# A change to a kernel

A Trainium2 kernel in raw Bass. Each change is traced through the code before it is run; then its result is given, and at the end why.

## The inputs

From the reference program:

~~~python
kernel_name = 'mk_cond_resid_d2_seqx_r2_80887e'
_drawn_inputs = setup_inputs
def setup_inputs(seed: int=0):
    np.random.seed(seed)
    _w = jnp.asarray
    def _rec_inputs():
        import jax
        import jax.numpy as jnp
        _rk = jax.random.key(seed)
        x = 0.5 + 0.2887 * jax.random.normal(jax.random.fold_in(_rk, 1), (2, 2048, 512), jnp.float32)
        _lenS = 2048 - jax.random.randint(jax.random.fold_in(_rk, 7), (2,), 0, max(1, 2048 // 4) + 1, jnp.int32)
        _lenS2 = 2048 - jax.random.randint(jax.random.fold_in(_rk, 8), (2,), 0, max(1, 2048 // 4) + 1, jnp.int32)
        condB_zX = jax.random.uniform(jax.random.fold_in(_rk, 11), (2,), jnp.float32, 0.0, 0.983423)
        condB_zY = jax.random.uniform(jax.random.fold_in(_rk, 12), (2,), jnp.float32, 0.0, 0.979075)
        condB_zR = jax.random.uniform(jax.random.fold_in(_rk, 13), (2,), jnp.float32, 0.0, 0.9968)
        itok_B_0_2 = jax.random.randint(jax.random.fold_in(_rk, 14), (2,), 0, 3, jnp.int32)
        return (x, condB_zX, condB_zY, condB_zR, itok_B_0_2)
    x, condB_zX, condB_zY, condB_zR, itok_B_0_2 = _rec_inputs()
    def _L0_cond_setup():
        import jax, jax.numpy as jnp
        import numpy as np
        key = jax.random.key(seed)
        k1, k2, k3, k4 = jax.random.split(key, 4)
        B, H, W = (64, 512, 512)
        return {'y': jax.random.uniform(k1, (B, H, W), dtype=jnp.float32), 'zX': jax.random.uniform(k2, (B, 1), dtype=jnp.float32), 'zY': jax.random.uniform(k3, (B, 1), dtype=jnp.float32), 'zR': jax.random.uniform(k4, (B, 1), dtype=jnp.float32), 'dx': 1, 'dy': 1}
    _L0_cond_all = _L0_cond_setup()
    _L0_cond_in = {k: v for k, v in _L0_cond_all.items() if k in ()}
    del _L0_cond_all
    def _L1_cond_setup():
        import jax, jax.numpy as jnp
        import numpy as np
        NEG_INF = -1e+30
        key = jax.random.key(seed)
        k1, k2, k3, k4, k5 = jax.random.split(key, 5)
        B, S, D, A = (16, 512, 512, 128)
        hidden = jax.random.normal(k1, (B, S, D), dtype=jnp.float32)
        W1 = jax.random.normal(k2, (D, A), dtype=jnp.float32) / np.sqrt(D)
        b1 = jax.random.normal(k3, (A,), dtype=jnp.float32) * 0.01
        v = jax.random.normal(k4, (A,), dtype=jnp.float32) / np.sqrt(A)
        prompt_type_ids = jax.random.randint(k5, (B,), 0, 3, dtype=jnp.int32)
        return {'hidden': hidden, 'W1': W1, 'b1': b1, 'v': v, 'prompt_type_ids': prompt_type_ids}
    _L1_cond_all = _L1_cond_setup()
    _L1_cond_in = {k: v for k, v in _L1_cond_all.items() if k in ('W1', 'b1', 'v')}
    del _L1_cond_all
    return {'x': x, 'condB_zX': condB_zX, 'condB_zY': condB_zY, 'condB_zR': condB_zR, 'itok_B_0_2': itok_B_0_2, 'L1_cond_W1': _L1_cond_in['W1'], 'L1_cond_b1': _L1_cond_in['b1'], 'L1_cond_v': _L1_cond_in['v']}
def setup_inputs(seed=0):
    import zlib
    import numpy as np
    out = dict(_drawn_inputs(seed))
    spreads = {}
    factors = {}
    for name, (base, spread) in spreads.items():
        noise = np.random.default_rng([zlib.crc32(name.encode()), seed]).standard_normal(out[name].shape)
        drawn = base * np.exp(spread * noise) if base else spread * noise
        out[name] = jnp.asarray(drawn.astype(out[name].dtype))
    for name, factor in factors.items():
        out[name] = (out[name] * factor).astype(out[name].dtype)
    return out
~~~

## The kernel

This version passes the check below. Parts that the changes do not touch are left out, as marked.

~~~python
from contextlib import ExitStack
import concourse.bass as bass
from concourse import mybir
NB = 2
S = 2048
D = 512
A = 128
P = 128
DC = D // P
R = P - 2
KG = 8
GB = 4
FULL = 2 * KG
REST = S - FULL * R
HALF = P // 2
PAIRS = NB * KG + 1
LAST = NB * FULL
TILES = LAST + 1
# ... lines 19 to 21 left out
XS = 4
OS = 6
SINGLE = 28
WHOLE = 5
# ... lines 26 to 28 left out
FIRST = 1
ASIDE = (3,) + tuple(range(5, 17))
def build(nc, x, zX, zY, zR, itok, W1, b1, v, out):
# ... lines 32 to 34 left out
    with ctx:
        def sb(name, shape, dt=f32):
            return ctx.enter_context(nc.sbuf_tensor(name, shape, dt))
        def pb(name, shape):
            return ctx.enter_context(nc.psum_tensor(name, shape, f32))
        def sem(name):
            return ctx.enter_context(nc.semaphore(name))
        X1 = sb("X1", [P, TILES, D])
        xin3 = sb("xin3", [P, XS * 2 * 3 * D])
        x3 = xin3[:, :].rearrange("p (s h q d) -> p s h q d", s=XS, h=2, q=3)
        xin = x3[:, :, :, 1, :]
# ... lines 46 to 52 left out
        M4 = sb("M4", [P, 2, GB, P])
        Mz = sb("Mz", [P, P])
        ident = sb("ident", [P, P])
        offd = sb("offd", [P, P])
        tri = sb("tri", [P, 3, P])
        maskT = sb("maskT", [P, 2, P])
        triC = sb("triC", [P, 2, P])
        onesC = sb("onesC", [P, 3, P])
        scl = sb("scl", [P, 2])
        nscl = sb("nscl", [P, 2])
        bia = sb("bia", [P, 2])
        W1s = sb("W1s", [P, DC, A])
        vb = sb("vb", [A, 2])
        zrow = sb("zrow", [1, 3, NB])
# ... lines 67 to 72 stand in the diff
        cnti = sb("cnti", [P, FULL + 2], i32)
        cnt = sb("cnt", [P, FULL + 2])
        e = sb("e", [P, TILES])
        sc = sb("sc", [P, LAST])
        cs = sb("cs", [P, NB, FULL + 1])
# ... lines 78 to 101 left out
        xps = pb("xps", [P, 2, D])
        tps = pb("tps", [P, 2, D])
        U = pb("U", [P, 2, D])
        hps = pb("hps", [P, D])
        sps = pb("sps", [P, D])
# ... lines 107 to 122 stand in the diff
        s_tok = sem("s_tok")
        s_set = sem("s_set")
        s_z = sem("s_z")
        s_zlast = sem("s_zlast")
        s_cz2 = sem("s_cz2")
        s_one = sem("s_one")
        s_con = sem("s_con")
# ... lines 130 to 132 left out
        s_msk = sem("s_msk")
        s_pool = sem("s_pool")
        s_tri = sem("s_tri")
        s_vabs = sem("s_vabs")
        s_v1 = sem("s_v1")
        s_ty = sem("s_ty")
        s_bia = sem("s_bia")
        s_fast = sem("s_fast")
# ... lines 141 to 154 left out
        s_ev = sem("s_ev")
        s_T = sem("s_T")
# ... lines 157 to 169 left out
        s_f = sem("s_f")
        s_c = sem("s_c")
# ... lines 172 to 188 left out
        def turned_as(i):
            return (i + FIRST) % 2 if i < 2 else i
# ... lines 191 to 194 left out
        def place(i):
            k, b = divmod(i, GB)
            return b // 2, R * (2 * k + b % 2)
# ... lines 198 to 201 left out
        def carried(j):
            i = in_order(j)
            n, r = place(i)
            if r == R * (FULL - 1):
                return HALF * n, LAST
            return 0, i + 1 if i % 2 == 0 else i + GB - 1
        def aside(p):
            return sum(q <= p for q in ASIDE)
# ... lines 210 to 224 stand in the diff
            return 16 * sum(1 for j in range(TILES) if j // 2 % 3 == q and (j >= SINGLE or j % 2 == 0)) + (16 if LAST // 2 % 3 == q else 0)
        @block.sync
        def _(sp):
            def load(p):
                to, done = xin[:, p % XS, :, :], s_x[p % XS]
                if p >= XS:
                    q = p - XS
                    sp.wait_ge(s_lr, q + 1)
                    if q in ASIDE:
                        sp.wait_ge(s_ux, aside(q))
                        sp.wait_ge(s_ud, aside(q))
                    else:
                        sp.wait_ge(s_sq, inside(q))
                        sp.wait_ge(s_A, inside(q))
                if p == PAIRS - 1:
                    load_last()
                    return
                if p >= WHOLE:
                    n, r = place(2 * p)
# ... lines 244 to 257 stand in the diff
                for n in range(NB):
                    at = HALF * n
                    for q in range(3):
                        up = REST + 1 if q < 2 else REST
                        sp.dma_start(to[at:at + up, q, :], x[n, S - REST - 2 + q:S - REST - 2 + q + up, :]).then_inc(done, 16)
                    sp.dma_start(to[at + REST:at + REST + 1, 2, :], x[n, S - 2:S - 1, :]).then_inc(done, 16)
            def load_near():
                p = 3
                n, r = place(2 * p)
                for q in (0, 2):
                    rows_of_two = bass.AP(tensor=x.tensor, offset=(n * S + r - 2 + q) * D, ap=[[D, P], [R * D, 2], [1, D]])
                    sp.dma_start(x3[:, p, :, q, :], rows_of_two).then_inc(s_near, 16)
# ... lines 270 to 274 left out
            def store_single(j):
                src, done = outs[:, j % OS, :], s_store[j // 2 % 3]
# ... lines 277 to 292 left out
            for k in range(KG):
                j = GB * (k - 1)
                for h in range(2):
                    p = 2 * k + 2 * XS - 1 + h
                    if p < PAIRS:
                        load(p)
                    if k >= 1:
                        store(j + 2 * h)
            for j in range(SINGLE, TILES):
                store_single(j)
# ... lines 303 to 312 stand in the diff
            act.wait_ge(s_one, 1)
            nc.scalar.activation(spare[:, :], one[:, :], ACT.Exp)
# ... lines 315 to 320 stand in the diff
                for h in range(w):
                    x_there(act, p, h)
                if p >= 3:
                    act.wait_ge(s_ev, p - 2)
                nc.scalar.activation(sq[:, p % 3, 0:w, :], xin[:, p % XS, 0:w, :], ACT.Square).then_inc(s_sq, 1)
            def factor_of_x(p):
# ... lines 327 to 329 left out
                act.wait_ge(s_ev, gone(p))
# ... lines 331 to 334 left out
                nc.scalar.activation(home(p)[:, 0:w, :], xin[:, p % XS, 0:w, :], ACT.Identity,
                                     bias=cdia[:, n:n + 1], scale=nzR[:, n:n + 1]).then_inc(s_u, 1)
            def keep_x1T(i):
                k = i // GB
                b = i - GB * k
                act.wait_ge(s_T, turned_as(i) + 1)
                if k >= 2:
                    act.wait_ge(s_h, k)
                nc.scalar.activation(x1T[:, k % 2, :, b * P:(b + 1) * P],
                                     tps[:, i % 2, :].rearrange("p (c t) -> p c t", c=DC), ACT.Copy).then_inc(s_xT, 1)
            def tanh(k):
                act.wait_ge(s_h, k + 2)
                if k >= 1:
                    act.wait_ge(s_s, k)
                if k == 0:
                    act.wait_ge(s_vb, 1)
                nc.scalar.activation(hT[:, :], hps[:, :], ACT.Tanh, bias=vb[:, 1:2]).then_inc(s_hT, 1)
            def tanh_last():
                act.wait_ge(s_hz, 1)
                nc.scalar.activation(hTz[:, :], xps[:, 0, 0:P], ACT.Tanh, bias=vb[:, 1:2]).then_inc(s_hzT, 1)
            def exp(k):
                i = GB * k
                act.wait_ge(s_s, k + 1)
                if k == 0:
                    act.wait_ge(s_bia, 2)
                nc.scalar.activation(e[:, i:i + GB], hps[:, 0:GB], ACT.Exp,
                                     bias=bia[:, 0:1], scale=scl[:, 0:1]).then_inc(s_e, 1)
            def keep_scores(k):
                i = GB * k
                act.wait_ge(s_s, k + 1)
                nc.scalar.activation(sc[:, i:i + GB], hps[:, 0:GB], ACT.Copy).then_inc(s_sc, 1)
            def exp_last():
                act.wait_ge(s_s, KG + 1)
                nc.scalar.activation(e[:, LAST:TILES], sps[:, LAST:TILES], ACT.Exp,
                                     bias=bia[:, 1:2], scale=scl[:, 1:2]).then_inc(s_e, 1)
            def weights(k, which=range(GB)):
                act.wait_ge(s_e, k + 1)
                if k >= 2:
                    act.wait_ge(s_U, GB * (k - 1))
                if k == 0:
                    act.wait_ge(s_msk, 2)
                for m in which:
                    i = in_order(GB * k + m)
                    nc.scalar.activation(M4[:, k % 2, i - GB * k, :], maskT[:, 0, :], ACT.Copy, scale=e[:, i:i + 1]).then_inc(s_M, 1)
            def weights_last():
                act.wait_ge(s_e, KG + 1)
# ... lines 381 to 388 stand in the diff
                                         scale=cnt[:, 2 * k + h:2 * k + h + 1]).then_inc(s_lc, 1)
            def carry(j):
                at, to = carried(j)
                act.wait_ge(s_U, j + 1)
                act.wait_ge(s_T, to + 1)
                nc.scalar.activation(X1[at:at + 1, to, :], bank(j)[0:1, :], ACT.Copy).then_inc(s_cz, 1)
            def carry_last():
                at, to = carried(LAST - 1)
                act.wait_ge(s_U, LAST)
                act.wait_ge(s_T, to + 1)
                for cols in HALVES:
                    nc.scalar.activation(X1[at:at + 1, to, cols], bank(LAST - 1)[0:1, cols], ACT.Copy).then_inc(s_cy, 1)
            def columns():
                act.wait_ge(s_col, 1)
                nc.scalar.activation(vb[:, :], col, ACT.Copy).then_inc(s_vb, 1)
# ... lines 404 to 409 stand in the diff
                for n in range(NB):
                    half = slice(HALF * n, HALF * (n + 1))
                    nc.scalar.activation(z[half, :, 2:3], each[half, :, n:n + 1], ACT.Copy).then_inc(s_zlast, 1)
            def halves_taken():
                act.wait_ge(s_zlast, 2)
                to = cdia[:, 2:3]
                nc.scalar.activation(nzR[:, 2:3], z[:, 2, 2:3], ACT.Copy, scale=-1.0).then_inc(s_cz2, 1)
                nc.scalar.activation(to, z[:, 0, 2:3], ACT.Identity, bias=one[:, 0:1], scale=-2.0).then_inc(s_cz2, 1)
                act.wait_ge(s_cz2, 2)
                nc.scalar.activation(spare[:, :], z[:, 1, 2:3], ACT.Identity, bias=to, scale=-2.0).then_inc(s_cz2, 1)
                act.wait_ge(s_cz2, 3)
                nc.scalar.activation(to, z[:, 2, 2:3], ACT.Identity, bias=spare[:, 0:1], scale=1.0).then_inc(s_cz2, 1)
            def biases():
                act.wait_ge(s_v1, 1)
                act.wait_ge(s_nscl, 1)
                for q in range(2):
# ... lines 426 to 445 stand in the diff
                    for i in group(k + 1)[0:2]:
# ... lines 447 to 482 stand in the diff
                    carry(j + 3)
                    weights(k, (3,))
            weights_last()
            keep_scores(KG - 1)
            for j in range(GB * (KG - 1), LAST - 1):
# ... lines 488 to 490 left out
            act.dma_start(out[1, S - REST:S, :], outs[HALF + 1:HALF + REST + 1, LAST % OS, :]).then_inc(s_store[LAST // 2 % 3], 16)
            act.wait_ge(s_fast, 1)
            short = act.value_load(fasti[0:1, 0:1])
            with act.If(short == 0):
                for n in range(NB):
# ... lines 496 to 502 left out
                    for c in range(DC):
# ... lines 504 to 508 left out
                        at = HALF * n + 1
# ... lines 510 to 514 left out
        def _(pool):
            seq = [0]
            def link(ins):
                seq[0] += 1
                ins.then_inc(s_pool, 1)
                pool.wait_ge(s_pool, seq[0])
# ... lines 521 to 526 left out
            def left_right(p):
                w = len(tiles_of(p))
                src, to = xin[:, p % XS, 0:w, :], lr[:, p % 3, 0:w, :]
                for h in range(w):
                    x_there(pool, p, h)
                if p >= 3:
                    pool.wait_ge(s_ev, p - 2)
                pool.tensor_tensor(to[:, :, 0:D:D - 1], src[:, :, 1:D - 1:D - 3], src[:, :, 1:D - 1:D - 3], ALU.add)
                pool.tensor_tensor(to[:, :, 1:D - 1], src[:, :, 0:D - 2], src[:, :, 2:D], ALU.add).then_inc(s_lr, 1)
            def above_below(p):
                w = len(tiles_of(p))
                if p < WHOLE:
                    pool.wait_ge(s_near, 32)
                else:
                    x_there(pool, p, 0)
                pool.wait_ge(s_ev, p - 2)
                pool.tensor_tensor(sq[:, p % 3, 0:w, :], x3[:, p % XS, 0:w, 0, :], x3[:, p % XS, 0:w, 2, :], ALU.add).then_inc(s_ud, 1)
            def local(p):
                left_right(p)
                if p in ASIDE:
# ... lines 547 to 553 stand in the diff
            link(pool.memset(scl[0:1, 0:1], 0.0))
            link(pool.iota(cnti[:, 0:FULL], pattern=[[R, FULL]], base=0, channel_multiplier=1))
            link(pool.iota(cnti[:, FULL:FULL + 2], pattern=[[-HALF, 2]], base=FULL * R, channel_multiplier=1))
            pool.nop().then_inc(s_pat, 1)
# ... lines 558 to 561 left out
            for side in (1, -1):
                link(pool.affine_select(out=offd[:, :], in_=offd[:, :], compare_op=ALU.not_equal, fill=1.0, base=side,
                                        pattern=[[-1, P]], channel_multiplier=1))
            pool.nop().then_inc(s_con, 1)
            pool.wait_ge(s_set, 3)
# ... lines 567 to 599 stand in the diff
        def _(dve):
            vec = nc.vector
            def chain(s):
                seq = [0]
                def link(ins):
                    seq[0] += 1
                    ins.then_inc(s, 1)
                    dve.wait_ge(s, seq[0])
                return link
            link = chain(s_dve)
            glink = [chain(s) for s in s_dg]
            def settings():
# ... lines 612 to 622 left out
                vec.nop().then_inc(s_scl, 1)
                for q, (a, b) in enumerate(((1, P), (1, HALF), (HALF + 1, P))):
                    link(vec.tensor_copy(onesC[:, q, a:b], scl[:, 0:1].to_broadcast([P, b - a])))
# ... lines 626 to 641 stand in the diff
                    dve.wait_ge(s_in, 1)
                    dve.wait_ge(s_two, 1)
                    vec.scalar_tensor_tensor(out=xps[:, h, :], in0=sq[:, 0, h, :], scalar=nzR[:, 0:1], in1=xps[:, h, :],
                                             op0=ALU.mult, op1=ALU.add).then_inc(s_part, 1)
                    dve.wait_ge(s_part, 1)
                    dve.wait_ge(s_sum, 1)
                    vec.scalar_tensor_tensor(out=X1[:, h, :], in0=lr[:, 0, h, :], scalar=z[:, 0, 0:1], in1=xps[:, h, :],
                                             op0=ALU.mult, op1=ALU.add).then_inc(s_done, 1)
            def evict(p):
# ... lines 651 to 672 left out
            def decision():
                dve.wait_ge(s_v1, 1)
                dve.wait_ge(s_ty, 1)
                vec.tensor_copy(tf[:, :], tall).then_inc(s_tok, 1)
                link(vec.tensor_scalar(f[:, 0:1], tall[:, 0:1], 0.0, None, ALU.is_equal))
                link(vec.tensor_scalar(f[:, 1:2], tall[:, 1:2], 0.0, f[:, 0:1], ALU.is_equal, ALU.mult))
                vec.tensor_scalar(fasti[:, :], total, V_MAX, f[:, 1:2], ALU.is_le, ALU.mult).then_inc(s_fast, 1)
            def types():
# ... lines 681 to 684 left out
                link(vec.tensor_scalar(t[:, 2, :], t[:, 2, :], -1.0, 1.0, ALU.mult, ALU.add))
                for k, flag in enumerate((1, 0, 2)):
                    link(vec.tensor_scalar(allow[:, k, :], t[:, flag, :], -1.0, 1.0, ALU.mult, ALU.add))
                link(vec.tensor_scalar(pen[:, :, :], allow[:, :, :], BIG, -BIG, ALU.mult, ALU.add))
                link(vec.tensor_tensor(cslope[:, :], t[:, 0, :], t[:, 1, :], ALU.subtract))
# ... lines 690 to 700 stand in the diff
                    dve.wait_ge(s_L, KG)
                    count = cnt[:, 2 * k:2 * k + 2].rearrange("p (o h) -> p o h", o=1).to_broadcast([P, NB, 2])
                    vec.tensor_tensor(sps[:, LN + i:LN + i + GB].rearrange("p (n h) -> p n h", n=NB),
                                      sps[:, LC + i:LC + i + GB].rearrange("p (n h) -> p n h", n=NB), count, ALU.mult).then_inc(s_lc, 2)
                dve.wait_ge(s_lc, 2 * k + 2)
                vec.reciprocal(fac[:, i:i + GB], sps[:, LN + i:LN + i + GB]).then_inc(s_f, 1)
            def factors_last():
                dve.wait_ge(s_Lz, 1)
                vec.tensor_tensor(sps[:, LN + LAST:LN + TILES], sps[:, LC + LAST:LC + TILES], cnt[:, FULL:FULL + 1], ALU.mult).then_inc(s_lc, 1)
                dve.wait_ge(s_lc, 2 * KG + 1)
                vec.reciprocal(fac[:, LAST:TILES], sps[:, LN + LAST:LN + TILES]).then_inc(s_f, 1)
            def output(j):
# ... lines 713 to 721 left out
                vec.scalar_tensor_tensor(out=outs[:, j % OS, :], in0=bank(j), scalar=fac[:, i:i + 1], in1=X1[:, i, :],
                                         op0=ALU.mult, op1=ALU.add).then_inc(s_o, 1)
            def output_last():
                to = outs[:, LAST % OS, :]
                dve.wait_ge(s_f, KG + 1)
                dve.wait_ge(s_store[LAST // 2 % 3], 16 * (LAST // OS))
                for h, cols in enumerate(HALVES):
                    dve.wait_ge(s_Uy, h + 1)
                    vec.scalar_tensor_tensor(out=to[:, cols], in0=tps[:, h, 0:D // 2], scalar=fac[:, LAST:TILES], in1=X1[:, LAST, cols],
                                             op0=ALU.mult, op1=ALU.add).then_inc(s_o, 1)
            def middle(j):
# ... lines 733 to 738 stand in the diff
                for j in range(GB * (KG - 1), LAST):
                    output(j)
# ... lines 741 to 770 stand in the diff
                def turned(to, full, rest):
                    for h in range(2):
                        lk(vec.transpose(tb[:, :, :], full(h)))
                        for q in range(4):
                            a, b = (1 if q == 0 else 0), (31 if q == 3 else 32)
                            for c in range(4):
                                at = R * h + 32 * q + a - 1
# ... lines 778 to 786 left out
                col = sc[:, :].rearrange("p (k b) -> p k b", b=GB)
# ... lines 788 to 821 left out
                unit = one[:, 0:1].to_broadcast([P, S])
# ... lines 823 to 831 left out
                for c in range(DC):
# ... lines 833 to 856 left out
                    lk(vec.transpose(tbm[:, 0:HALF], mF[:, FULL * R:FULL * R + HALF]))
                    for q in range(4):
                        for b in range(2):
                            at = HALF * n + 32 * b
                            lk(vec.tensor_copy(natm[at:at + 32, 32 * q:32 * q + 32], tbm[32 * q:32 * q + 32, 32 * b:32 * b + 32]))
                    half = slice(HALF * n, HALF * (n + 1))
# ... lines 863 to 877 stand in the diff
            def stencil_first():
                pe.wait_ge(s_tri, 1)
                for h, s_done in ((FIRST, s_A0), (1 - FIRST, s_A)):
                    x_there(pe, 0, h)
                    mm(xps[:, h, :], tri[:, 0, :], xin[:, 0, h, :], start=True, stop=True).then_inc(s_done, 1)
            def stencil(p):
                n = kind(p)
                pe.wait_ge(s_tri, max(n + 1, 2))
                if gone(p) >= 1:
                    pe.wait_ge(s_ev, gone(p))
                for h, i in enumerate(tiles_of(p)):
                    x_there(pe, p, h)
                    last = mm(home(p)[:, h, :], tri[:, n, :], xin[:, p % XS, h, :], start=True, stop=True)
                last.then_inc(s_A, 1)
            def turn(i):
                if i == FIRST:
                    pe.wait_ge(s_ev0, 1)
                else:
# ... lines 896 to 903 stand in the diff
            def w1_product(k, part=slice(0, GB * P)):
                pe.wait_ge(s_xT, GB * k + part.stop // P)
                if k >= 1:
                    pe.wait_ge(s_sc, k)
                else:
                    pe.wait_ge(s_w, 16)
                for c in range(DC):
                    last = mm(hps[:, part], W1s[:, c, :], x1T[:, k % 2, c, part], start=(c == 0), stop=(c == DC - 1))
                last.then_inc(s_h, 1)
            def w1_last():
                pe.wait_ge(s_xT, TILES)
                pe.wait_ge(s_ev, PAIRS)
                for c in range(DC):
                    last = mm(xps[:, 0, 0:P], W1s[:, c, :], x1T[:, KG % 2, c, 0:P], start=(c == 0), stop=(c == DC - 1))
                last.then_inc(s_hz, 1)
            def scores(k):
                pe.wait_ge(s_hT, k + 1)
                for b in range(GB):
                    last = mm(hps[:, b:b + 1], hT[:, b * P:(b + 1) * P], vb[:, 0:1], start=True, stop=True)
                last.then_inc(s_s, 1)
            def scores_last():
                pe.wait_ge(s_hzT, 1)
                pe.wait_ge(s_f, KG - 1)
                pe.wait_ge(s_fast, 1)
                mm(sps[:, LAST:TILES], hTz[:, :], vb[:, 0:1], start=True, stop=True).then_inc(s_s, 1)
            def lengths(k):
                i = GB * k
                to = sps[:, LC + i:LC + i + GB]
                pe.wait_ge(s_e, KG + 1 if k == KG - 1 else k + 1)
                pe.wait_ge(s_cs, 2 * k + 2)
                if k >= 1:
                    pe.wait_ge(s_f, k)
                else:
                    pe.wait_ge(s_msk, 2)
                    pe.wait_ge(s_bia, 2)
                if k == TYPES:
                    pe.wait_ge(s_tf, 1)
                    mm(tall, unit, tfrow[:, :], start=True, stop=True).then_inc(s_ty, 1)
                mm(to, triC[:, 0, :], e[:, i:i + GB], start=True, stop=False)
                mm(to, onesC[:, 0, :], cs[:, :, 2 * k:2 * k + 2], start=False, stop=True).then_inc(s_L, 1)
            def lengths_last():
                to = sps[:, LC + LAST:LC + TILES]
                pe.wait_ge(s_cs, 2 * KG + 1)
                pe.wait_ge(s_f, KG)
                mm(to, triC[:, 1, :], e[:, LAST:TILES], start=True, stop=False)
                mm(to, onesC[:, 1, :], cs[:, 0, FULL:FULL + 1], start=False, stop=False)
                mm(to, onesC[:, 2, :], cs[:, 1, FULL:FULL + 1], start=False, stop=True).then_inc(s_Lz, 1)
            def pooled(j):
                i, k = in_order(j), j // GB
                pe.wait_ge(s_M, j + 1)
                if j >= 2:
# ... lines 955 to 960 stand in the diff
            def pooled_last():
                pe.wait_ge(s_M, TILES)
                pe.wait_ge(s_cz, LAST - 1)
                for h, cols in enumerate(HALVES):
                    pe.wait_ge(s_cy, h + 1)
                    mm(tps[:, h, 0:D // 2], Mz[:, :], X1[:, LAST, cols], start=True, stop=True).then_inc(s_Uy, 1)
            def warm(*widths):
                for w in widths:
# ... lines 969 to 1021 stand in the diff
            pooled_last()
_INS = ["x", "condB_zX", "condB_zY", "condB_zR", "itok_B_0_2", "L1_cond_W1", "L1_cond_b1", "L1_cond_v"]
# ... lines 1024 to 1037 left out
~~~

## The check

Each version is built for the chip and then run in the instruction-level simulator with its race detector on. The run must end, and the outputs must be finite and agree with the reference within bounds. A version can fail by a data race, a semaphore race, a deadlock, NaN or inf, wrong values, a read of memory that it has not written, or a refusal by the build. The simulator fills memory that was never written with NaN and refuses most reads of bytes that still belong to an earlier tile. The race detector takes semaphore waits and drains, with what follows from them, as order. Queue order serves between TensorE's matmuls and transposes, except in the row-tile case below; on another engine it does not order a compute instruction's write after an earlier compute instruction's read, whatever the distance. It also counts as data races, when nothing orders them, two engines on one PSUM bank and 32-partition quadrant, reads included; two matmuls from different row tiles of one tiling mode into one bank and quadrant; and two Pool instructions in which different Q7 cores both read or both write the same 16 partitions, the cores being counted from each operand's start partition. A wait on an engine's compute instruction covers its earlier compute instructions. Most reads of SBUF or PSUM bytes last written under another tensor's name are refused, padding included.

## Change 1, to the kernel above

~~~diff
--- before.py
+++ after.py
@@ -67,6 +67,7 @@
         vabs = sb("vabs", [A, 1])
         z = sb("z", [P, 3, 3])
         cdia = sb("cdia", [P, 3])
+        off = sb("off", [P, 2])
         nzR = sb("nzR", [P, 3])
         one = sb("one", [P, 1])
         spare = sb("spare", [P, 1])
@@ -107,16 +108,19 @@
         LC, LN = 64, 128
         unit = hTz[0:1, :]
         rows = M4[0:1, 1, 0:2, :]
-        minus = M4[0:1, 1, 2, :]
-        zall, col = sps[:, 256:262], tps[:, 0, 0:2]
-        dia = sps[:, 268:270]
+        zall, col = sps[:, 256:262], sps[:, 268:270]
         total, tall = sps[:, 264:265], sps[:, 265:267]
         s_x = [[sem(f"s_x_slot{k}_{h}") for h in range(2)] for k in range(XS)]
         s_small = sem("s_small")
+        s_edge = sem("s_edge")
         s_ti = sem("s_ti")
         s_w = sem("s_w")
         s_rows = sem("s_rows")
         s_zall = sem("s_zall")
+        s_off = sem("s_off")
+        s_dia = sem("s_dia")
+        s_sel = sem("s_sel")
+        s_mk = sem("s_mk")
         s_col = sem("s_col")
         s_vb = sem("s_vb")
         s_tf = sem("s_tf")
@@ -210,15 +214,15 @@
         def inside(p):
             return p + 1 - aside(p)
         def home(p):
-            return U if p in (1, 3) else xps
+            return U if p in (1, 3, 5) else xps
         def gone(p):
-            return {1: 0, 2: 1, 3: 2, 4: 3}.get(p, p)
+            return {1: 0, 2: 1, 3: 2, 4: 3, 5: 4, 6: 5}.get(p, p)
         def loads_of(p, h):
             if p == PAIRS - 1:
                 return 8 if h == 0 else 0
-            if p >= WHOLE:
+            if p >= NB:
                 return 1 if h == 0 else 0
-            return 3 if p < NB and h == 0 else 1
+            return 1
         def loaded(p, h):
             return 16 * sum(loads_of(q, h) for q in range(p % XS, p + 1, XS))
         def stored(q):
@@ -244,14 +248,15 @@
                     rows_of_three = bass.AP(tensor=x.tensor, offset=(n * S + r - 2) * D, ap=[[D, P], [R * D, 2], [1, 3 * D]])
                     sp.dma_start(x3[:, p % XS, :, :, :].rearrange("p h q d -> p h (q d)"), rows_of_three).then_inc(done[0], 16)
                     return
+                if p >= NB:
+                    n, r = place(2 * p)
+                    rows_of_one = bass.AP(tensor=x.tensor, offset=(n * S + r - 1) * D, ap=[[D, P], [R * D, 2], [1, D]])
+                    sp.dma_start(to, rows_of_one).then_inc(done[0], 16)
+                    return
                 for h in (FIRST, 1 - FIRST):
                     n, r = place(2 * p + h)
-                    if r == 0:
-                        sp.dma_start(to[2:P, h, :], x[n, 1:P - 1, :]).then_inc(done[h], 16)
-                        sp.dma_start(to[0:1, h, :], x[n, 1:2, :]).then_inc(done[h], 16)
-                        sp.dma_start(to[1:2, h, :], x[n, 0:1, :]).then_inc(done[h], 16)
-                    else:
-                        sp.dma_start(to[:, h, :], x[n, r - 1:r - 1 + P, :]).then_inc(done[h], 16)
+                    up = 2 if r == 0 else 0
+                    sp.dma_start(to[up:P, h, :], x[n, r - 1 + up:r - 1 + P, :]).then_inc(done[h], 16)
             def load_last():
                 done = s_x[(PAIRS - 1) % XS][0]
                 to = x3[:, (PAIRS - 1) % XS, 0, :, :]
@@ -303,10 +308,15 @@
             for q in range(OS // 2):
                 sp.wait_ge(s_store[q], stored(q))
         def x_there(eng, p, h):
-            eng.wait_ge(s_x[p % XS][h], loaded(p, h))
+            if loads_of(p, h) > 0:
+                eng.wait_ge(s_x[p % XS][h], loaded(p, h))
+            if p < NB and h == 0:
+                eng.wait_ge(s_edge, 32)
         @block.scalar
         def _(act):
             act.dma_start(zrow[:, 0, :], zX.rearrange("(o n) -> o n", o=1)).then_inc(s_small, 16)
+            for at, row in ((0, 1), (1, 0)):
+                act.dma_start(xin[at:at + 1, 0:NB, 0, :], x[:, row:row + 1, :].rearrange("n o d -> o n d")).then_inc(s_edge, 16)
             act.dma_start(rows[:, 0, :], v.rearrange("(o a) -> o a", o=1)).then_inc(s_rows, 16)
             act.dma_start(rows[:, 1, :], b1.rearrange("(o a) -> o a", o=1)).then_inc(s_rows, 16)
             act.dma_start(ti[:, :], itok.rearrange("(o n) -> o n", o=1)).then_inc(s_ti, 16)
@@ -315,6 +325,9 @@
             def squared_first():
                 for h, s_done in ((FIRST, s_sq0), (1 - FIRST, s_sq)):
                     x_there(act, 0, h)
+                    if h != FIRST:
+                        act.wait_ge(s_off, 1)
+                        nc.scalar.activation(cdia[:, 0:2], off[:, :], ACT.Identity, bias=one[:, 0:1]).then_inc(s_dia, 1)
                     nc.scalar.activation(sq[:, 0, h, :], xin[:, 0, h, :], ACT.Square).then_inc(s_done, 1)
             def squared(p):
                 w = len(tiles_of(p))
@@ -381,8 +394,6 @@
                 nc.scalar.activation(Mz[:, :], maskT[:, 1, :], ACT.Copy, scale=e[:, LAST:TILES]).then_inc(s_M, 1)
             def counted(k):
                 act.wait_ge(s_L, k + 1)
-                if k == 0:
-                    act.wait_ge(s_msk, 2)
                 for h in range(2):
                     i = GB * k + h
                     nc.scalar.activation(sps[:, LN + i:LN + i + 3:2], sps[:, LC + i:LC + i + 3:2], ACT.Copy,
@@ -404,6 +415,23 @@
                 nc.scalar.activation(vabs[:, :], col[:, 0:1], ACT.Abs).then_inc(s_vabs, 1)
                 act.wait_ge(s_ti, 16)
                 nc.scalar.activation(tfrow[:, :], ti[:, :], ACT.Copy).then_inc(s_tf, 1)
+            def masks():
+                act.wait_ge(s_sel, 1)
+                other = maskT[0:HALF, 1, HALF:P]
+                nc.scalar.activation(other, other, ACT.Copy, scale=0.0).then_inc(s_mk, 1)
+                act.wait_ge(s_mk, 1)
+                nc.scalar.activation(triC[:, :, :], maskT[:, :, :], ACT.Copy).then_inc(s_mk, 1)
+                act.wait_ge(s_mk, 2)
+                for to in (triC[0:1, :, 1:P], triC[HALF:HALF + 1, 1, HALF + 1:P]):
+                    nc.scalar.activation(to, to, ACT.Copy, scale=0.0).then_inc(s_mk, 1)
+                nc.scalar.activation(maskT[:, 0, 0:1], scl[:, 0:1], ACT.Copy).then_inc(s_mk, 1)
+                act.wait_ge(s_mk, 5)
+                nc.scalar.activation(maskT[0:1, 0, 0:1], one[0:1, 0:1], ACT.Copy).then_inc(s_msk, 1)
+            def first_carries():
+                for n in range(NB):
+                    i = 2 * n
+                    act.wait_ge(s_T, turned_as(i) + 1)
+                    nc.scalar.activation(X1[0:1, i, :], one[0:1, 0:1].to_broadcast([1, D]), ACT.Copy, scale=0.0).then_inc(s_c, 1)
             def halves():
                 act.wait_ge(s_tri, 2)
                 each = zall.rearrange("p (q n) -> p q n", n=NB)
@@ -426,20 +454,30 @@
                     nc.scalar.activation(bia[:, q:q + 1], total, ACT.Copy, scale=nscl[:, q:q + 1]).then_inc(s_bia, 1)
             squared_first()
             squared(1)
-            columns()
             halves()
             squared(2)
+            masks()
             for i in (FIRST, 1 - FIRST):
                 keep_x1T(i)
             factor_of_x(3)
             for i in (2, 3):
                 keep_x1T(i)
+            columns()
+            squared(4)
             act.wait_ge(s_scl, 1)
             nc.scalar.activation(nscl[:, :], scl[:, :], ACT.Copy, scale=-1.0).then_inc(s_nscl, 1)
+            for i in (4, 5):
+                keep_x1T(i)
             biases()
-            halves_taken()
-            squared(4)
-            for k in range(KG):
+            factor_of_x(5)
+            tanh(0)
+            for i in (6, 7):
+                keep_x1T(i)
+            exp(0)
+            keep_scores(0)
+            weights(0)
+            first_carries()
+            for k in range(1, KG):
                 j = GB * (k - 1)
                 tanh(k)
                 if k + 1 < KG:
@@ -447,36 +485,29 @@
                         keep_x1T(i)
                 else:
                     keep_x1T(LAST)
-                if k >= 1:
-                    carry(j)
-                    if k == KG - 1:
-                        tanh_last()
-                    carry(j + 1)
-                if 2 * k + 4 in ASIDE and 2 * k + 4 < PAIRS - 1:
+                counted(k - 1)
+                carry(j)
+                if k == KG - 1:
+                    tanh_last()
+                carry(j + 1)
+                if 2 * k + 4 < PAIRS - 1:
                     factor_of_x(2 * k + 4)
-                if 2 * k + 6 < PAIRS and 2 * k + 6 not in ASIDE:
-                    squared(2 * k + 6)
                 exp(k)
                 if k + 1 < KG:
                     keep_scores(k)
+                    if 2 * k + 4 == PAIRS - 1:
+                        factor_of_x(PAIRS - 1)
                     for i in group(k + 1)[2:4]:
                         keep_x1T(i)
-                else:
-                    exp_last()
-                if k == 0:
-                    factor_of_x(2 * k + 5)
-                    counted(k)
-                    weights(k)
-                elif k + 1 < KG:
-                    if 2 * k + 4 == PAIRS - 1:
-                        factor_of_x(PAIRS - 1)
                     carry(j + 2)
                     carry(j + 3)
-                    counted(k)
                     if 2 * k + 5 < PAIRS:
                         factor_of_x(2 * k + 5)
                     weights(k)
-                else:
+                    if k == 1:
+                        halves_taken()
+                else:
+                    exp_last()
                     weights(k, (0, 1))
                     carry(j + 2)
                     weights(k, (2,))
@@ -547,7 +578,6 @@
                     above_below(p)
             pool.memset(one[:, :], 1.0).then_inc(s_one, 1)
             pool.memset(unit, 1.0).then_inc(s_one, 1)
-            pool.memset(minus, -2.0).then_inc(s_one, 1)
             link(pool.memset(scl[:, 0:1], 1.0))
             link(pool.affine_select(out=scl[:, 0:1], in_=scl[:, 0:1], compare_op=ALU.is_ge, fill=0.0, base=R,
                                     pattern=[[0, 1]], channel_multiplier=-1))
@@ -567,33 +597,20 @@
             for q in range(2):
                 link(pool.affine_select(out=maskT[:, q, :], in_=maskT[:, q, :], compare_op=ALU.is_ge, fill=0.0, base=0,
                                         pattern=[[1, P]], channel_multiplier=-1))
-            def masks():
-                link(pool.memset(maskT[0:HALF, 1, HALF:P], 0.0))
-                link(pool.tensor_copy(triC[:, :, :], maskT[:, :, :]))
-                link(pool.memset(triC[0:1, :, 1:P], 0.0))
-                link(pool.memset(triC[HALF:HALF + 1, 1, HALF + 1:P], 0.0))
-                link(pool.tensor_copy(maskT[:, 0, 0:1], scl[:, 0:1]))
-                link(pool.memset(maskT[0:1, 0, 0:1], 1.0))
-                pool.nop().then_inc(s_msk, 1)
+            pool.nop().then_inc(s_sel, 1)
             def sums(k):
                 for h in range(2):
                     pool.wait_ge(s_e, k + 1)
                     pool.wait_ge(s_cs, 2 * k + h + 1)
                     q = 2 * k + h
                     pool.tensor_tensor(cs[:, :, q + 1], cs[:, :, q], e[:, GB * k + h:GB * k + h + 3:2], ALU.add).then_inc(s_cs, 1)
-            masks()
             left_right_first()
             for p in range(1, 5):
                 local(p)
             for k in range(KG):
-                if k == 0:
-                    left_right(5)
-                    sums(0)
-                    above_below(5)
-                else:
-                    if 2 * k + 5 < PAIRS:
-                        local(2 * k + 5)
-                    sums(k)
+                if 2 * k + 5 < PAIRS:
+                    local(2 * k + 5)
+                sums(k)
                 if 2 * k + 6 < PAIRS:
                     local(2 * k + 6)
         @block.vector
@@ -626,16 +643,25 @@
                 link(vec.tensor_copy(cnt[:, :], cnti[:, :]))
                 link(vec.tensor_copy(cnt[HALF:P, FULL:FULL + 1], cnt[HALF:P, FULL + 1:FULL + 2]))
                 vec.memset(cnt[0:1, :], 1.0).then_inc(s_msk, 1)
+            def constants():
+                dve.wait_ge(s_zall, 1)
+                vec.tensor_copy(z[:, :, 0:2], zall.rearrange("p (q n) -> p q n", n=NB)).then_inc(s_z, 1)
+                dve.wait_ge(s_z, 1)
+                link(vec.scalar_tensor_tensor(out=off[:, :], in0=zall[:, 0:2], scalar=-2.0, in1=z[:, 2, 0:2], op0=ALU.mult, op1=ALU.add))
+                vec.scalar_tensor_tensor(out=off[:, :], in0=zall[:, 2:4], scalar=-2.0, in1=off[:, :],
+                                         op0=ALU.mult, op1=ALU.add).then_inc(s_off, 1)
+                dve.wait_ge(s_off, 1)
+                dve.wait_ge(s_con, 1)
             def tridiagonal(n):
                 by = U[:, 0, n * P:(n + 1) * P]
-                link(vec.scalar_tensor_tensor(out=by, in0=ident[:, :], scalar=dia[:, n:n + 1], in1=ident[:, :],
-                                              op0=ALU.mult, op1=ALU.add))
-                vec.scalar_tensor_tensor(out=tri[:, n, :], in0=offd[:, :], scalar=zall[:, NB + n:NB + n + 1], in1=by,
+                if n == 0:
+                    link(vec.scalar_tensor_tensor(out=by, in0=ident[:, :], scalar=off[:, n:n + 1], in1=ident[:, :],
+                                                  op0=ALU.mult, op1=ALU.add))
+                else:
+                    dve.wait_ge(s_dia, 1)
+                    link(vec.tensor_scalar(by, ident[:, :], cdia[:, n:n + 1], None, ALU.mult))
+                vec.scalar_tensor_tensor(out=tri[:, n, :], in0=offd[:, :], scalar=z[:, 1, n:n + 1], in1=by,
                                          op0=ALU.mult, op1=ALU.add).then_inc(s_tri, 1)
-            def constants():
-                link(vec.tensor_scalar(nzR[:, 0:2], zall[:, 4:6], -1.0, None, ALU.mult))
-                link(vec.tensor_scalar(cdia[:, 0:2], dia, 1.0, None, ALU.add))
-                vec.tensor_copy(z[:, :, 0:2], zall.rearrange("p (q n) -> p q n", n=NB)).then_inc(s_z, 1)
             def evict_first():
                 for h, s_in, s_two, s_sum, s_part, s_done in ((FIRST, s_A0, s_sq0, s_lr0, s_sqd0, s_ev0),
                                                               (1 - FIRST, s_A, s_sq, s_lr, s_sqd, s_ev)):
@@ -690,11 +716,6 @@
                 link(vec.tensor_scalar(cbase[:, :], t[:, 1, :], float(S + 1), None, ALU.mult))
                 link(vec.scalar_tensor_tensor(out=cbase[:, :], in0=t[:, 2, :], scalar=float(S - 1), in1=cbase[:, :],
                                               op0=ALU.mult, op1=ALU.add))
-            def first_carries():
-                for n in range(NB):
-                    i = 2 * n
-                    dve.wait_ge(s_T, turned_as(i) + 1)
-                    vec.memset(X1[0:1, i, :], 0.0).then_inc(s_c, 1)
             def factors(k):
                 i = GB * k
                 if k == KG - 1:
@@ -733,6 +754,7 @@
                 output(j)
                 output(j + 1)
             def ending():
+                factors(KG - 2)
                 middle(GB * (KG - 2))
                 middle(GB * (KG - 2) + 2)
                 factors(KG - 1)
@@ -741,30 +763,23 @@
                 factors_last()
                 output_last()
             settings()
-            dve.wait_ge(s_con, 1)
-            dve.wait_ge(s_zall, 1)
+            constants()
             tridiagonal(0)
-            constants()
+            link(vec.tensor_scalar(nzR[:, 0:2], zall[:, 4:6], -1.0, None, ALU.mult))
             tridiagonal(1)
-            dve.wait_ge(s_z, 1)
             evict_first()
             for p in range(1, 4):
                 evict(p)
-            for k in range(KG - 1):
+            evict(4)
+            evict(5)
+            for k in range(1, KG - 1):
                 j = GB * (k - 1)
-                if k >= 1:
-                    middle(j)
-                if 2 * k + 4 < PAIRS - 1:
-                    evict(2 * k + 4)
-                if k >= 1:
-                    middle(j + 2)
-                else:
-                    first_carries()
-                if 2 * k + 5 < PAIRS - 1:
+                factors(k - 1)
+                middle(j)
+                evict(2 * k + 4)
+                middle(j + 2)
+                if 2 * k + 5 < PAIRS:
                     evict(2 * k + 5)
-                else:
-                    evict(PAIRS - 1)
-                factors(k)
             def general(n):
                 lk = glink[n]
                 a_f, b_f, a_b, b_b = (ab[:, q, :] for q in range(4))
@@ -863,15 +878,15 @@
                     lk(vec.tensor_tensor(natm[half, :], natm[half, :], X1[half, LAST, cols], ALU.add))
                     vec.nop().then_inc(s_nat[n], 1)
             decision()
-            ending()
             dve.wait_ge(s_fast, 1)
             short = dve.value_load(fasti[0:1, 0:1])
             with dve.If(short == 0):
+                ending()
                 types()
                 for n in range(NB):
                     general(n)
             with dve.Else():
-                dve.nop()
+                ending()
         @block.tensor
         def _(pe):
             mm = nc.tensor.matmul
@@ -896,8 +911,6 @@
                     pe.wait_ge(s_ev, i // 2 + 1)
                 if i >= 2:
                     pe.wait_ge(s_xT, turned_as(i - 2) + 1)
-                else:
-                    pe.wait_ge(s_vabs, 1)
                 for c in range(DC):
                     last = nc.tensor.transpose(tps[:, i % 2, c * P:(c + 1) * P], X1[:, i, c * P:(c + 1) * P], ident[:, :])
                 last.then_inc(s_T, 1)
@@ -955,6 +968,7 @@
                     pe.wait_ge(s_cz, j - 1)
                 else:
                     pe.wait_ge(s_c, j + 1)
+                    pe.wait_ge(s_ev, 6)
                 if 2 <= j < LAST - 2:
                     pe.wait_ge(s_o, j - 1)
                 mm(bank(j), M4[:, k % 2, i - GB * k, :], X1[:, i, :], start=True, stop=True).then_inc(s_U, 1)
@@ -969,53 +983,53 @@
                     mm(hps[:, 0:w], one[:, 0:1].to_broadcast([P, P]), one[:, 0:1].to_broadcast([P, w]), start=True, stop=True)
             pe.wait_ge(s_one, 1)
             warm(512, 320)
-            pe.wait_ge(s_one, 3)
+            pe.wait_ge(s_one, 2)
             pe.wait_ge(s_small, 48)
-            mm(dia, unit, zrow[:, 2, :], start=True, stop=False)
-            mm(dia, minus, zrow[:, 0, :], start=False, stop=False)
-            mm(dia, minus, zrow[:, 1, :], start=False, stop=True)
             mm(zall, unit, zrow[:, :, :], start=True, stop=True).then_inc(s_zall, 1)
-            warm(384)
+            warm(512)
             stencil_first()
-            pe.wait_ge(s_rows, 32)
-            mm(col[:, 0:1], rows[:, 0, :], one[0:1, 0:1], start=True, stop=True)
-            mm(col[:, 1:2], rows[:, 1, :], one[0:1, 0:1], start=True, stop=True).then_inc(s_col, 1)
             stencil(1)
             for i in (FIRST, 1 - FIRST):
                 turn(i)
             stencil(2)
             for i in (2, 3):
                 turn(i)
+            pe.wait_ge(s_rows, 32)
+            pe.wait_ge(s_zlast, 2)
+            mm(col[:, 0:1], rows[:, 0, :], one[0:1, 0:1], start=True, stop=True)
+            mm(col[:, 1:2], rows[:, 1, :], one[0:1, 0:1], start=True, stop=True).then_inc(s_col, 1)
             w1_product(0, slice(0, 2 * P))
-            pe.wait_ge(s_zlast, 2)
+            stencil(4)
+            for i in (4, 5):
+                turn(i)
+            pe.wait_ge(s_vabs, 1)
             mm(total, one[:, 0:1].to_broadcast([A, P]), vabs[:, :], start=True, stop=True).then_inc(s_v1, 1)
             w1_product(0, slice(2 * P, GB * P))
-            for k in range(KG):
+            for i in (6, 7):
+                turn(i)
+            scores(0)
+            for k in range(1, KG):
                 j = GB * (k - 1)
-                if k >= 1:
-                    w1_product(k)
+                w1_product(k)
                 if k + 1 < KG:
                     for i in group(k + 1)[0:2]:
                         turn(i)
                 else:
                     turn(LAST)
-                if k >= 1:
-                    pooled(j)
-                    if k == KG - 1:
-                        w1_last()
-                    pooled(j + 1)
-                if 2 * k + 4 < PAIRS - 1 and 2 * k + 4 not in ASIDE:
-                    stencil(2 * k + 4)
+                lengths(k - 1)
+                pooled(j)
+                if k == KG - 1:
+                    w1_last()
+                pooled(j + 1)
                 scores(k)
                 if k == KG - 1:
                     scores_last()
-                if k + 1 < KG:
+                else:
                     for i in group(k + 1)[2:4]:
                         turn(i)
-                if k >= 1:
-                    pooled(j + 2)
-                    pooled(j + 3)
-                lengths(k)
+                pooled(j + 2)
+                pooled(j + 3)
+            lengths(KG - 1)
             for j in range(GB * (KG - 1), LAST):
                 pooled(j)
             lengths_last()
~~~

### Trace

1. The diff in order:
   - New SBUF `off`; `minus` and `dia` go; `col` moves from `tps` to `sps[:, 268:270]`. New semaphores `s_edge`, `s_off`, `s_dia`, `s_sel`, `s_mk`.
   - `home(5)` becomes U; `gone` and `loads_of` change; pairs 2 and 3 load in one DMA. The two swapped edge rows come from the scalar queue.
   - `x_there` skips empty slots and adds `s_edge`.
   - ACT takes `cdia`, `masks`, `first_carries`; `columns`, `halves_taken`, `squared(4)` move; `counted` loses an `s_msk` wait and runs one group later.
   - Pool loses `masks` and the `minus` memset.
   - DVE gets a new `constants`; `factors(k)` moves to iteration k+1, so `factors(KG - 2)` enters `ending`. `ending` goes into both branches, after `decision`.
   - PE: `turn` loses the `s_vabs` wait, `pooled` waits `s_ev` 6, `lengths(k)` moves to iteration k+1, `col` and `total` are issued later.

2. Loads. Are the edge rows ordered for readers? Row 1 of each sequence goes to partition 0 and row 0 to partition 1, in slots 0 and 1, h = 0; `up = 2` leaves those partitions to the scalar queue. `place(2)` gives n = 1, r = 0, so pair 1 matches. Two DMAs give 32, and `x_there` waits `s_edge` 32 for p < 2, h = 0. For pair 2, h = 1, `loads_of` is 0 and the wait is skipped, but h = 0 is waited first in every loop. Slot 0: pair 4 waits 16 + 16 = 32; one load each by p = 0 and p = 4. Closed.

3. Constants. `off` = zR − 2zX, then −2zY added, each with one PSUM input. `link` and `s_off` separate the steps. tri 0 uses ident·off + ident; tri 1 uses `cdia` = off + 1 from ACT, awaited by `s_dia`. Does ACT read `nzR` early in `factor_of_x(3)`, since `s_z` now precedes the `nzR` write? It waits `s_ev` at `gone(3)` = 2, raised by DVE after `link(... nzR ...)`. The read is covered by that wait.

4. U for pair 5. `evict_first` leaves `s_ev` 1 and `evict(3)` leaves 4. `factor_of_x(5)` waits `gone(5)` = 4, so pair 3 has left U. Pair 6 waits 5, after `evict(4)` left xps; pair 7 waits 7. `pooled(0)` waits `s_ev` 6, after `evict(5)`. Scratch `by` in U is read before `s_tri` 2, which `stencil(1)` awaits. Closed.

5. Masks on ACT. `s_sel` follows linked Pool selects. `s_mk` goes 1 (other block), 2 (triC), 3 and 4 (two triC rows), 5 (column 0); the last write waits 5 and raises `s_msk`. The DVE `cnt` memset is the second increment. `counted(0)` lost its wait, yet `weights(0)` earlier on ACT waits `s_msk` 2. Every byte of maskT was written by Pool under that name. Closed.

6. `col` in sps. PE waits `s_zlast` 2, which comes after `s_tri` 2 and so after the DVE reads of `zall`, and after the ACT reads in `halves`. ACT reads `col` after `s_col`; `total` waits `s_vabs`, whose instruction is later than the `vb` copy. `biases` reads `total`, and `lengths(0)` waits `s_bia` 2. No two engines overlap in the bank here.

7. Group pipeline, first trip. k = 1 on PE: `w1_product(1)` (`s_sc` 1), `turn`, `lengths(0)` (`s_e` 1, `s_cs` 2), `pooled(0)`. ACT: `tanh(1)`, then `counted(0)` on `s_L` 1. DVE `factors(0)` waits `s_lc` 2, then the outputs. Middle trip k = 4: `lengths(3)` waits `s_f` 3, raised by `factors(2)` at DVE k = 3. No cycle appears.

8. Last trip, k = 7. PE runs `w1_product(7)`, `turn(LAST)`, `lengths(6)`, `pooled(24)`, `w1_last`, `pooled(25)`, `scores(7)`, `scores_last`. `scores_last` waits `s_f` 7 and `s_fast` 1. DVE leaves its loop after k = 6, runs `decision`, then `ending` with `factors(6)`, which needs `lengths(6)`, already issued by PE. `TYPES` is in a left-out line; any value up to 6 lets `s_ty` arrive before `scores_last`. No deadlock.

9. The sps bank around `decision`. It is `[P, 512]` fp32, 2 KiB per partition, a single bank. `decision` reads it on DVE: `vec.tensor_copy(tf[:, :], tall)`, two reads of `tall`, and `total` in `vec.tensor_scalar(fasti[:, :], total, ...)`. Its waits on other engines are `s_v1` 1 and `s_ty` 1 only. Which PE or ACT accesses of sps may run then?

   `lengths(6)` writes `sps[:, 64 + 24:64 + 28]` over all 128 partitions. Its waits are `s_e` 7, `s_cs` 14, `s_f` 6. `s_f` 6 comes from `factors(5)` at DVE k = 6, before `middle(20)`, `evict(16)`, `middle(22)` and `decision`. The preceding `turn(LAST)` can wait `s_ev` 17 from `evict(16)`, still before `middle(22)` and `decision`. So nothing holds `lengths(6)` until `decision` has finished.

   In the other direction, is `decision` held until `lengths(6)` ends? DVE's last printed needs are `evict(16)`, fed by ACT at k = 6, and outputs 22 and 23, fed by PE's pooled products of k = 6. `s_ty` is raised by the `tall` matmul; even with `TYPES` = 6 it precedes the two `lengths(6)` matmuls in the same call. No wait on `s_L` 7 stands before `decision`.

10. Did the old order close this? Earlier the loop ended with `factors(6)`, which waits `s_lc` 14, hence `counted(6)` and `lengths(6)`, before `decision`. `lengths(7)` stood behind `scores_last`, which waits `s_fast`. Both sides were fenced; moving `factors(6)` into `ending` removes the first. `scores_last` still waits `s_fast`, but `lengths(6)` is in front of it.

11. ACT adds a second pair: `counted(6)` waits `s_L` 7 only, then reads and writes sps at offsets 64 and 128 while DVE may be in `decision`. The columns differ from 264 to 266, but the Trainium skill's PSUM page makes the collision unit bank × 32-partition quadrant, different addresses and reads included.

12. Weighing: loads, constants, masks, U and `col` close by named waits. The pair `lengths(6)` or `counted(6)` against the `decision` reads has no order either way on the printed lines, and a detector working from waits should report it before any wrong value shows. The left-out `output` and `evict` lines are the remaining doubt, though they belong to earlier products. The forecast is a PSUM bank race.

Verdict before the run: it fails with a data race (chance of passing: 8 in 100).

### Result

The version failed with a data race.

~~~text
PsumBankConflict: PSUM bank conflict (core 0): PE WRITE(sps) and the earlier DVE READ(sps) both use PSUM bank 7, partitions 0-31, and nothing orders them: the earlier instruction is DVE instruction #106 and engine PE is only synchronized with DVE instructions through #103.
Prior Instruction I-1174 : DVE TensorCopy wait:S[s_ty]>=1 out=[dt.float32@tf_set:[[2, 128], [1, 2]]] in=[dt.float32@sps_set+265:[[512, 128], [1, 2]]]  update:S[s_tok]++1
Current Instruction I-3726 :  PE Matmult wait:S[s_f]>=6 out=[dt.float32@sps_set+88:[[512, 128], [1, 4]]] in=[dt.float32@e_set+24:[[33, 128], [1, 4]], dt.float32@triC_set:[[256, 128], [1, 128]]] start_tensor_calc=True stop_tensor_calc=False tile_size=(128, 128) tile_position=(0, 0) 
~~~

## Trying a fix

Steps 9 and 10 found it: DVE #106 is the `tall` copy, and the PE write at `sps` offset 88 is `lengths(6)`, held only by `s_f` 6. The repair must restore `factors(KG - 2)` before `decision`, which orders `lengths(6)` and `counted(6)` alike.

~~~diff
--- before.py
+++ after.py
@@ -755,5 +755,4 @@
                 output(j + 1)
             def ending():
-                factors(KG - 2)
                 middle(GB * (KG - 2))
                 middle(GB * (KG - 2) + 2)
@@ -878,4 +877,5 @@
                     lk(vec.tensor_tensor(natm[half, :], natm[half, :], X1[half, LAST, cols], ALU.add))
                     vec.nop().then_inc(s_nat[n], 1)
+            factors(KG - 2)
             decision()
             dve.wait_ge(s_fast, 1)
~~~

`factors(6)` waits `s_lc` 14, so both accesses end before `decision` reads the bank, and the next PE write, in `scores_last`, waits `s_fast`. No cycle appears: `lengths(6)` and `counted(6)` need only earlier evictions and outputs, and `pooled(24)` and `pooled(25)` need `s_o` 23 and 24, already raised by `middle(22)`. `s_f` still reaches 7 once. The remaining risk is a later fault in the two branches or in left-out lines, which the first stop could hide. Chance of passing: 83 in 100.

The patched version passed the check.

The run confirms that the patched version passes, though it was not run on a chip. The patch cures the fault; it gives up only deferring `factors(6)` past `decision`. "held only by `s_f` 6" is false: `lengths(6)` also waits `s_e` 7 and `s_cs` 14, and `turn(LAST)` in front of it waits on `s_ev`. "must restore" is too strong: a DVE wait for `s_lc` 14 ahead of `decision` would order both accesses too. "need only earlier evictions and outputs" leaves out `s_f` 6, which `lengths(6)` also needs from DVE; `factors(5)` raises it earlier in DVE's order, so no cycle follows.

## Why change 1 failed

The Trainium skill's PSUM page gives the rule: two engines may not access one bank and quadrant at once, whatever the columns, and colliding reads mostly return wrong data. Before the change, the `s_lc` wait inside `factors(KG - 2)` fenced the bank ahead of `decision`, and `s_fast` fenced it behind. A chip would be harmed whenever the two accesses overlap.

The trace in hindsight. The forecast was right. Step 9 decided it, and step 10 names the lost fence correctly. Step 1 is short by one pair: with `WHOLE = 5` the new branch `if p >= NB:` loads pairs 2, 3 and 4 in one DMA each, not only 2 and 3; the forecast does not rest on it. Step 8 rests on the left-out value of `TYPES`, and the patched version keeps its bound: up to 6, the `tall` matmul is still issued without waiting on `decision`. The doubt in step 12 about the left-out `output` and `evict` lines is settled for this pair by the synchronization count in the message. Step 11 gives the bases `LC` and `LN` as the offsets: for `counted(6)` the columns are 88 to 91 and 152 to 155, which changes nothing in its argument. Step 11's `counted(6)` pair was not reported; the patched version orders it through `s_lc` 14.

To carry over. When a stage that shares a PSUM bank and 32-partition quadrant with an unrelated access is moved past that access, check whether the stage's own waits were the only order between two engines there, whatever the columns.
